# A change to a kernel

A Trainium2 kernel in raw Bass. Each change is traced through the code before it is run; then its result is given, and at the end why.

## The inputs

From the reference program:

~~~python
kernel_name = 'mk_adaln_ffn_d1_seqx_r2_87f809'
~~~

The reference program's inputs, by name, type and shape:

~~~text
x: float32 [32, 128, 2048]
cond_128: float32 [32, 128]
fside_S_0: float32 [128]
L0_cond_weight: float32 [128, 32, 9]
L0_cond_c_weight: float32 [128, 128]
L0_ffn_W_base: float32 [2048, 2048]
L0_ffn_b_base: float32 [2048]
L0_ffn_lora_A: float32 [16, 8, 2048]
L0_ffn_lora_B: float32 [16, 2048, 8]
L0_ffn_router_W: float32 [16, 2048]
L0_ffn_router_b: float32 [16]
L0_ffn_domain_prior: float32 [16]
L0_ffn_active: int32 [4]
~~~

## The kernel

This version passes the check below. Parts that the changes do not touch are left out, as marked.

~~~python
from contextlib import ExitStack
import concourse.bass as bass
from concourse import mybir
ALU = mybir.AluOpType
ACT = mybir.ActivationFunctionType
AX = mybir.AxisListType
F32 = mybir.dt.float32
F16 = mybir.dt.float16
BF16 = mybir.dt.bfloat16
I32 = mybir.dt.int32
ABSMAX = bass.bass_isa.ReduceOp.absmax
P = 128
N = 32
L = 2048
O = 2048
# ... lines 16 to 19 left out
M = L // R
TAP = K + R - 1
OC = 512
NOC = O // OC
KB = L // P
MB = M // P
E = 16
EA = 4
RK = 8
ZR = EA * RK
ZC = ZR + EA
SCALING = 16.0 / 8.0
EPS = 1e-12
EXPONENT = 0x7F800000
TOP = 2.0 ** 13
# ... lines 35 to 43 stand in the diff
        def sb(name, shape, dt):
            return ctx.enter_context(nc.sbuf_tensor(name, shape, dt))
        def sem(name):
            return ctx.enter_context(nc.semaphore(name))
        W16 = sb("W16", [P, (NOC * KB + LAG) * 2 * OC], F16)
        W32 = W16[:, :].bitcast(F32)
        xf = sb("xf", [P, G, M], F32)
        xh = sb("xh", [P, 2, G, M + 2], F16)
        hs = sb("hs", [P, 2, OC], F32)
# ... lines 53 to 65 stand in the diff
        cst = sb("cst", [P, 16], F32)
        cmx = sb("cmx", [P, 16], F32)
        wmx = sb("wmx", [P, NOC, KB], F32)
        junk = sb("junk", [P, 2, OC], BF16)
        wam = sb("wam", [P, NOC, 2], F32)
# ... lines 71 to 80 stand in the diff
        actf = sb("actf", [P, 4, EA], F32)
        jrow = sb("jrow", [P, EA], F32)
# ... lines 83 to 90 stand in the diff
        early = h16[:, 0, :, :, :].rearrange("p a k c -> p (a k c)").bitcast(F32)
        cT_sb = early[:, 0:N]
        cwT_sb = early[:, N:N + P]
        ctxn = early[0:N, 2 * P:3 * P]
        iot = early[:, 3 * P:4 * P]
        ioti = early[:, 4 * P:5 * P].bitcast(I32)
        cw_sb = early[:, 5 * P:5 * P + CG * K]
        late = W32[:, ((NOC - 1) * KB + LAG) * OC:(NOC * KB + LAG) * OC]
        A_raw = late[:, 0:L]
# ... lines 100 to 113 stand in the diff
        in_cw = sem("in_cw")
        in_A = sem("in_A")
        in_R = sem("in_R")
        in_B = sem("in_B")
        in_rb = sem("in_rb")
        in_b = sem("in_b")
# ... lines 120 to 126 stand in the diff
        prior_ready = sem("prior_ready")
        log_ready = sem("log_ready")
# ... lines 129 to 140 left out
        a_left = sem("a_left")
        a_max = sem("a_max")
        a_allmax = sem("a_allmax")
# ... lines 144 to 156 stand in the diff
        w_allmax = sem("w_allmax")
        w_scale = sem("w_scale")
# ... lines 159 to 162 left out
        xr_in = [sem("xr_in0"), sem("xr_in1")]
# ... lines 164 to 171 left out
        conv_done = sem("conv_done")
        bank_free = sem("bank_free")
# ... lines 174 to 179 stand in the diff
        z_ready = sem("z_ready")
# ... lines 181 to 193 stand in the diff
        def wraw(oc, kb, n=1):
            at = (oc * KB + kb + LAG) * OC
            return W32[:, at:at + n * OC]
        @block.sync
        def _(sp):
            def load_ctx(n):
                row = ctx_rows[n:n + 1, :] if isinstance(n, int) else ctx_rows[bass.ds(n, 1), :]
                sp.dma_start(ctxb[:, :], row.partition_broadcast(P)).then_inc(c_in, 16)
            def load_x(n):
                sp.wait_ge(x_hi, n)
                sp.wait_ge(x_lo, n)
                sp.dma_start(xf[:, :, :], xc[n]).then_inc(x_in, 16)
                load_ctx(n)
            def load_res(n, b):
                sp.dma_start(xres[:, b, :], xr[n]).then_inc(xr_in[b], 16)
            def load_w(oc):
                for q in range(4):
                    sp.dma_start(wraw(oc, 4 * q, 4), wt[oc, :, q * 4 * OC:(q + 1) * 4 * OC]).then_inc(in_W[oc][q], 16)
            sp.dma_start(cw_sb, cw).then_inc(in_cw, 16)
            sp.dma_start(xf[:, :, :], xc[0]).then_inc(x_in, 16)
            sp.wait_ge(t_zeroed, 1)
            for r in range(R):
                sp.dma_start(T32[r * CG:(r + 1) * CG, :, r * CG:(r + K) * CG], wconv).then_inc(in_T, 16)
            sp.dma_start(A_raw, loraA).then_inc(in_A, 16)
            sp.dma_start(R_raw, routerW).then_inc(in_R, 16)
            sp.dma_start(rbp[0:E, 0:2], router_bp).then_inc(in_rb, 16)
            sp.wait_ge(ctx_stored, 16)
            load_ctx(0)
# ... lines 222 to 254 stand in the diff
            with sp.Fori(2, N - 4, 2) as t:
                for b in range(2):
# ... lines 257 to 260 left out
            sp.wait_ge(out_done, 64 * N)
        @block.gpsimd
        def _(pool):
# ... lines 264 to 266 left out
            nc.gpsimd.memset(onesr[:, :], 1.0).then_inc(padded, 1)
            nc.gpsimd.memset(xh[:, :, :, 0:1], 0.0).then_inc(padded, 1)
# ... lines 269 to 276 stand in the diff
                pool.wait_ge(w_allmax, oc + 1)
            pool.wait_ge(c_max, 1)
            nc.gpsimd.partition_all_reduce(cmx[:, 8:11], cmx[:, 0:3], P, ABSMAX).then_inc(c_allmax, 1)
            pool.wait_ge(c_allmax, 1)
            pool.wait_ge(x_max, 1)
            nc.gpsimd.partition_all_reduce(amx[:, 1:2], amx[:, 0:1], P, ABSMAX).then_inc(x_allmax, 1)
            pool.wait_ge(x_allmax, 1)
            all_max(0)
# ... lines 285 to 299 stand in the diff
                pool.wait_ge(x_max, n + 1)
                pool.sem_inc(max_seen, 1)
                nc.gpsimd.partition_all_reduce(amx[:, 1:2], amx[:, 0:1], P, ABSMAX).then_inc(x_allmax, 1)
        @block.scalar
        def _(act):
            act.dma_start(acti[:, :], active.partition_broadcast(P)).then_inc(in_act, 16)
# ... lines 306 to 308 left out
            nc.scalar.copy(ctxn, Z[0:N, 0:P]).then_inc(ctx_left, 1)
            act.wait_ge(ctx_left, 1)
            act.dma_start(ctx_rows, ctxn).then_inc(ctx_stored, 16)
            def split_x(n, b):
                act.wait_ge(x_scale, n + 1)
                nc.scalar.activation(xh[:, 0, :, 1:M + 1], xf[:, :, :], ACT.Copy, scale=sc[:, b, 1:2]).then_inc(x_hi, 1)
            def split_h(n, b, mb):
                act.wait_ge(bank_free, 4 * n + mb + 1 + START_C)
                nc.scalar.activation(h16[:, b, 0, 4 * mb:4 * mb + 4, :].rearrange("p k c -> p (k c)"), hs[:, mb % 2, :],
                                     ACT.Copy, scale=sc[:, b, 2:3]).then_inc(h_hi, 1)
            def split_w(oc, kbs):
                act.wait_ge(w_scale, oc + 1)
                for kb in kbs:
                    if oc * KB + kb >= LAG:
                        act.wait_ge(w_lo, oc * KB + kb - LAG + 1)
                    nc.scalar.activation(wslot(oc, kb, 0), wraw(oc, kb), ACT.Copy, scale=wsc[:, oc, 0:1]).then_inc(w_hi, 1)
            summed = [0]
            def sum_w(oc, qs):
                for q in qs:
                    act.wait_ge(in_W[oc][q], 16)
                    for kb in range(4 * q, 4 * q + 4):
                        summed[0] += 1
                        if summed[0] > 2:
                            act.wait_ge(w_sum, summed[0] - 2)
                        nc.scalar.activation(junk[:, summed[0] % 2, :], wraw(oc, kb), ACT.Abs,
                                             accum_out=wmx[:, oc, kb:kb + 1]).then_inc(w_sum, 1)
            def exp(t):
                act.wait_ge(sm_step, SM_STEPS * t + 4)
# ... lines 337 to 343 stand in the diff
            split_x(0, 0)
            act.wait_ge(prior_ready, 1)
# ... lines 346 to 348 left out
            split_h(0, 0, 1)
            sum_w(0, [2, 3])
# ... lines 351 to 366 stand in the diff
            nc.scalar.activation(A16[:, :, ZR:ZC], AT32[:, :, ZR:ZC], ACT.Copy, scale=cst[:, 4:5]).then_inc(a_hi, 1)
            act.wait_ge(t_lo, 1)
            split_h(1, 1, 0)
# ... lines 370 to 385 stand in the diff
            exp(1)
            sum_w(2, [3])
            split_w(2, range(KB))
            sum_w(3, range(MAX_QUARTERS[3], 3))
# ... lines 390 to 414 left out
        def _(dve):
            step = [0]
            def link(ins):
                step[0] += 1
                ins.then_inc(dve_link, 1)
                dve.wait_ge(dve_link, step[0])
            nc.vector.memset(cmx[:, :], FLOOR).then_inc(y_free, START_Y)
            nc.vector.memset(tmp[:, :], 0.0).then_inc(bank_free, START_C)
# ... lines 423 to 425 left out
            link(nc.vector.tensor_tensor(actf[:, 2, :], actf[:, 0, :], actf[:, 1, :], ALU.add))
            link(nc.vector.tensor_scalar(actf[:, 3, :], actf[:, 2, :], 0.0, float(E - 1), ALU.max, ALU.min))
            dve.wait_ge(iotas, 2)
            link(nc.vector.tensor_scalar(jrow[:, :], actf[:, 3, :], float(RK), None, ALU.mult))
            nc.vector.tensor_copy(iot, ioti)
            link(nc.vector.tensor_copy(pcol[:, :], part[:, :]))
# ... lines 432 to 440 stand in the diff
                nc.vector.tensor_reduce(amx[:, 0:1], xf[:, :, :], AX.XY, ALU.max, apply_absolute_value=True).then_inc(x_max, 1)
            SCALE_STEPS = 5
            def scale_x(n, b):
                def wait(k):
                    dve.wait_ge(scale_step, SCALE_STEPS * n + k)
# ... lines 446 to 448 left out
                nc.vector.tensor_scalar(sc[:, b, 0:1], amx[:, 1:2], FLOOR, None, ALU.max).then_inc(scale_step, 1)
                wait(1)
# ... lines 451 to 453 left out
                nc.vector.tensor_scalar(tmp[:, 2:3], sc[:, b, 0:1], cmx[:, 10:11], cmx[:, 9:10], ALU.mult, ALU.add).then_inc(scale_step, 1)
                wait(2)
# ... lines 456 to 459 left out
                nc.vector.tensor_scalar(tmp[:, 4:5], tmp[:, 1:2], UNTOP, cst[:, 8:9], ALU.mult, ALU.mult).then_inc(scale_step, 1)
                wait(3)
                nc.vector.tensor_scalar(sc[:, b, 3:4], tmp[:, 3:4], TOP, None, ALU.mult).then_inc(scale_step, 1)
                nc.vector.tensor_scalar(tmp[:, 5:6], sc[:, b, 1:2], cst[:, 0:1], None, ALU.mult).then_inc(scale_step, 1)
                wait(5)
                nc.vector.tensor_tensor(sc[:, b, 2:3], tmp[:, 4:5], sc[:, b, 3:4], ALU.mult).then_inc(x_scale, 1)
            def split_x(n, b):
                dve.wait_ge(x_hi, n + 1)
                nc.vector.scalar_tensor_tensor(out=xh[:, 1, :, 1:M + 1], in0=xf[:, :, :], scalar=sc[:, b, 1:2],
                                               in1=xh[:, 0, :, 1:M + 1], op0=ALU.mult, op1=ALU.subtract).then_inc(x_lo, 1)
# ... lines 470 to 492 left out
            def make_scales(lo, hi):
                link(nc.vector.tensor_scalar(cmx[:, 8 + lo:8 + hi], cmx[:, 8 + lo:8 + hi], FLOOR, None, ALU.max))
                nc.vector.tensor_scalar(cst[:, lo:hi].bitcast(I32), cmx[:, 8 + lo:8 + hi].bitcast(I32), EXPONENT, EXPONENT,
                                        ALU.bitwise_and, ALU.bitwise_xor)
                link(nc.vector.tensor_scalar(cst[:, 8 + lo:8 + hi].bitcast(I32), cmx[:, 8 + lo:8 + hi].bitcast(I32), EXPONENT, None,
                                             ALU.bitwise_and))
                nc.vector.tensor_scalar(cst[:, 8 + lo:8 + hi], cst[:, 8 + lo:8 + hi], UNTOP, None, ALU.mult)
                return nc.vector.tensor_scalar(cst[:, lo:hi], cst[:, lo:hi], TOP, None, ALU.mult)
            def max_w(oc, qs):
                for q in qs:
                    dve.wait_ge(in_W[oc][q], 16)
                    nc.vector.tensor_reduce(wmx[:, oc, 4 * q:4 * q + 4], wraw(oc, 4 * q, 4).rearrange("p (k o) -> p k o", k=4), AX.X,
                                            ALU.max, apply_absolute_value=True).then_inc(w_qmax, 1)
            def scale_w(oc):
                maxed = sum(MAX_QUARTERS[0:oc + 1])
                dve.wait_ge(w_qmax, maxed)
                dve.wait_ge(w_sum, KB // 4 * (4 * (oc + 1) - maxed))
                nc.vector.tensor_reduce(wam[:, oc, 0:1], wmx[:, oc, :], AX.X, ALU.max).then_inc(w_max, 1)
# ... lines 511 to 514 left out
                link(nc.vector.tensor_scalar(wsc[:, oc, 1:2].bitcast(I32), wam[:, oc, 1:2].bitcast(I32), EXPONENT, None,
                                             ALU.bitwise_and))
                nc.vector.tensor_scalar(wsc[:, oc, 1:2], wsc[:, oc, 1:2], UNTOP, UNTOP, ALU.mult, ALU.mult)
                nc.vector.tensor_scalar(wsc[:, oc, 0:1], wsc[:, oc, 0:1], TOP, None, ALU.mult).then_inc(w_scale, 1)
            def low_w(oc, kbs):
                dve.wait_ge(w_scale, oc + 1)
                for kb in kbs:
# ... lines 522 to 532 stand in the diff
            max_x(0)
            dve.wait_ge(ctx_left, 1)
            nc.vector.tensor_reduce(cmx[0:N, 1:2], ctxn, AX.X, ALU.max, apply_absolute_value=True).then_inc(c_max, 1)
            dve.wait_ge(c_allmax, 1)
            make_scales(0, 3).then_inc(c_scale, 1)
# ... lines 538 to 540 left out
            nc.vector.tensor_scalar(rbp[0:E, 1:2], rbp[0:E, 1:2], EPS, None, ALU.add).then_inc(prior_ready, 1)
            dve.wait_ge(t_hi, 1)
            nc.vector.scalar_tensor_tensor(out=T16[:, 1, :, :], in0=T32, scalar=cst[:, 0:1],
                                           in1=T16[:, 0, :, :], op0=ALU.mult, op1=ALU.subtract).then_inc(t_lo, 1)
# ... lines 545 to 549 left out
            nc.vector.tensor_scalar(rpbc, rpbc, rbp[0:E, 3:4], None, ALU.add).then_inc(rpb_ready, 1)
# ... lines 551 to 559 left out
            low_w(0, range(KB // 2, 3 * KB // 4))
            scale_x(1, 1)
            scale_ctx(1)
            low_w(0, range(3 * KB // 4, KB))
            split_x(1, 1)
# ... lines 565 to 574 stand in the diff
            stage_h(1, 2)
            split_h(1, 1, 1)
            dve.wait_ge(a_hi, 2)
            nc.vector.scalar_tensor_tensor(out=A16[:, :, ZC:ZC + ZR], in0=AT32[:, :, 0:ZR], scalar=cst[:, 3:4],
                                           in1=A16[:, :, 0:ZR], op0=ALU.mult, op1=ALU.subtract).then_inc(a_lo, 1)
            nc.vector.scalar_tensor_tensor(out=A16[:, :, ZC + ZR:2 * ZC], in0=AT32[:, :, ZR:ZC], scalar=cst[:, 4:5],
                                           in1=A16[:, :, ZR:ZC], op0=ALU.mult, op1=ALU.subtract).then_inc(a_lo, 1)
# ... lines 582 to 592 stand in the diff
                def wait(k):
                    dve.wait_ge(sm_step, SM_STEPS * t + k)
                if not (isinstance(t, int) and t == 0):
                    dve.wait_ge(z_ready, t)
                dve.wait_ge(z_done, t + 1)
                nc.vector.tensor_scalar(yinv[:, b, 4:5], sc[:, b, 4:5], cst[:, 12:13], UNTOP, ALU.mult, ALU.mult)
                zb = bank[:, 0:2 * ZC]
                nc.vector.tensor_copy(zs[:, ZC:2 * ZC], zb[:, ZC:2 * ZC]).then_inc(sm_step, 1)
                wait(1)
                nc.vector.tensor_tensor(zs[:, 0:ZC], zb[:, 0:ZC], zs[:, ZC:2 * ZC], ALU.add).then_inc(sm_step, 1)
                wait(2)
                nc.vector.scalar_tensor_tensor(out=sm[:, 0:4], in0=zs[:, ZR:ZC], scalar=yinv[:, b, 4:5], in1=bias4[:, :],
                                               op0=ALU.mult, op1=ALU.add).then_inc(sm_step, 1)
                wait(3)
                nc.vector.tensor_reduce(sm[:, 4:5], sm[:, 0:4], AX.X, ALU.max, negate=True).then_inc(sm_step, 1)
                dve.wait_ge(sm_exp, t + 1)
                nc.vector.reciprocal(sm[:, 13:14], sm[:, 12:13]).then_inc(sm_step, 1)
# ... lines 610 to 687 stand in the diff
                    tile(t + b, b, True, True)
# ... lines 689 to 691 left out
        def _(pe):
            def conv(n, mb, free):
                pe.wait_ge(bank_free, free)
                for g in range(G):
                    o = C[mb % 2][:, g * P:(g + 1) * P]
                    for a in range(3):
                        for xp, wp in ((0, 0), (0, 1), (1, 0)):
                            mm = nc.tensor.matmul(o, xh[:, xp, g, mb * P + 2 - a:mb * P + 2 - a + P],
                                                  T16[:, wp, g, a * P:(a + 1) * P],
                                                  start=(a == 0 and xp == 0 and wp == 0), stop=(a == 2 and xp == 1))
                mm.then_inc(conv_done, 1)
            def z_products(b, kb, zbank):
                zb = zbank[:, 0:2 * ZC]
                nc.tensor.matmul(zb, h16[:, b, 0, kb, :], A16[:, kb, :], start=kb == 0, stop=False)
                return nc.tensor.matmul(zb[:, 0:ZC], h16[:, b, 1, kb, :], A16[:, kb, 0:ZC], start=False, stop=kb == KB - 1)
            def products(b, oc, bank, fresh=False, zbank=None):
                for kb in range(KB):
                    if fresh:
                        pe.wait_ge(w_lo, oc * KB + kb + 1)
# ... lines 711 to 729 stand in the diff
            nc.tensor.matmul(Z[0:N, 0:P], onesr[:, 0:N], biasr[:, :], start=False, stop=True).then_inc(ctx_made, 1)
            pe.wait_ge(sel_ready, 1)
            pe.wait_ge(in_A, 16)
            def picked(kb):
# ... lines 734 to 740 stand in the diff
            pe.wait_ge(t_lo, 1)
            pe.wait_ge(x_lo, 1)
            for mb in range(MB):
                conv(0, mb, mb + 1)
            pick_a(range(3 * KB // 4, KB))
            pe.wait_ge(in_R, 16)
            for kb in range(KB):
                mm = nc.tensor.matmul(picked(kb)[:, ZR:ZC], R_raw[:, kb * P:(kb + 1) * P], selr[0:E, :], start=True, stop=True)
            mm.then_inc(a_picked, 1)
# ... lines 750 to 757 stand in the diff
            pe.wait_ge(a_lo, 2)
            pe.wait_ge(bias4_left, 1)
# ... lines 760 to 825 stand in the diff
            tile(N - 2, 0, True)
            tile(N - 1, 1, False)
_OUT = (N, P, L)
def kernel(**inputs):
# ... lines 830 to 833 left out
    arrays = {
        "xc": i["x"].reshape(N, G, CG, M, R).transpose(0, 4, 2, 1, 3).reshape(N, P, G, M),
        "xr": i["x"],
        "wconv": i["L0_cond_weight"].reshape(G, CG, CG, K)[:, :, :, ::-1].transpose(2, 0, 3, 1).reshape(CG, G, K * CG),
        "ctx_w": np.concatenate([i["cond_128"].T, i["L0_cond_c_weight"].T], 1),
        "bias": i["fside_S_0"].reshape(1, P),
        "cw": i["L0_cond_weight"].reshape(P, CG * K),
        "wt": i["L0_ffn_W_base"].reshape(NOC, OC, MB, P, R).transpose(0, 3, 2, 4, 1).reshape(NOC, P, KB * OC),
# ... lines 842 to 848 stand in the diff
    arrays = {k: np.ascontiguousarray(v) for k, v in arrays.items()}
# ... lines 850 to 854 left out
~~~

## The check

Each version is built for the chip and then run in the instruction-level simulator with its race detector on. The run must end, and the outputs must be finite and agree with the reference within bounds. A version can fail by a data race, a semaphore race, a deadlock, NaN or inf, wrong values, a read of memory that it has not written, or a refusal by the build. The simulator fills memory that was never written with NaN and refuses most reads of bytes that still belong to an earlier tile. The race detector takes semaphore waits and drains, with what follows from them, as order. Queue order serves between TensorE's matmuls and transposes, except in the row-tile case below; on another engine it does not order a compute instruction's write after an earlier compute instruction's read, whatever the distance. It also counts as data races, when nothing orders them, two engines on one PSUM bank and 32-partition quadrant, reads included; two matmuls from different row tiles of one tiling mode into one bank and quadrant; and two Pool instructions in which different Q7 cores both read or both write the same 16 partitions, the cores being counted from each operand's start partition. A wait on an engine's compute instruction covers its earlier compute instructions. Most reads of SBUF or PSUM bytes last written under another tensor's name are refused, padding included.

## Change 1, to the kernel above

~~~diff
--- before.py
+++ after.py
@@ -35,9 +35,10 @@
 UNTOP = 2.0 ** -14
 FLOOR = 2.0 ** -40
 LAG = 4
+HUGE = 3e38
 START_C = 2
 START_Y = NOC
-SM_STEPS = 10
+SM_STEPS = 14
 def adaln_ffn(nc, xc, xr, wconv, ctx_w, bias, cw, wt, loraA, routerW, loraB, b_base, router_bp, active, out):
     ctx_rows = nc.dram_tensor("ctx_rows", (N, P), F32).ap()
     with ExitStack() as ctx:
@@ -53,13 +54,14 @@
         h16 = sb("h16", [P, 2, 2, KB, P], F16)
         T16 = sb("T16", [P, 2, G, TAP * CG], F16)
         A16 = sb("A16", [P, KB, 2 * ZC], F16)
-        Bs = sb("Bs", [P, 2, O], BF16)
+        B16 = sb("B16", [3 * ZR, O], F16)
+        biasb = sb("biasb", [P, O], F32)
         xres = sb("xres", [P, 2, O], F32)
         ctxb = sb("ctxb", [P, P], F32)
         ctxs = sb("ctxs", [P, P], F32)
-        identb = sb("identb", [P, P], BF16)
-        zcat = sb("zcat", [P, 2, 2 * P], BF16)
-        zT = sb("zT", [P, 2, 2 * P], BF16)
+        ident = sb("ident", [P, P], F16)
+        zcat = sb("zcat", [P, 2, P], F16)
+        zT = sb("zT", [P, 2, P], F16)
         sc = sb("sc", [P, 2, 8], F32)
         tmp = sb("tmp", [P, 8], F32)
         yinv = sb("yinv", [P, 2, 8], F32)
@@ -71,10 +73,10 @@
         wsc = sb("wsc", [P, NOC, 2], F32)
         amx = sb("amx", [P, 2], F32)
         zs = sb("zs", [P, 2 * ZC], F32)
-        zr = sb("zr", [P, 2, ZR], F32)
-        sm = sb("sm", [P, 24], F32)
-        sel = sb("sel", [P, ZR], F32)
-        selb = sb("selb", [P, ZR], BF16)
+        zr = sb("zr", [P, ZR], F32)
+        sm = sb("sm", [P, 26], F32)
+        sel = sb("sel", [P, 3 * ZR], F32)
+        picks = sb("picks", [P, 2], F32)
         selr = sb("selr", [P, EA], F32)
         acti = sb("acti", [P, EA], I32)
         part = sb("part", [P, 1], I32)
@@ -83,8 +85,6 @@
         pcol = sb("pcol", [P, 1], F32)
         rbp = sb("rbp", [P, 4], F32)
         bias4 = sb("bias4", [P, EA], F32)
-        braw = sb("braw", [P, 2, O // P], F32)
-        bpart = sb("bpart", [P, 3, O // P], BF16)
         onesr = sb("onesr", [1, P], F32)
         biasr = sb("biasr", [1, P], F32)
         T32 = h16[:, 1, :, :, :].rearrange("p a k c -> p (a k c)").bitcast(F32)[:, 0:G * TAP * CG].rearrange("p (g c) -> p g c", g=G)
@@ -100,14 +100,12 @@
         R_raw = late[0:E, L:2 * L]
         AT32 = late[:, 2 * L:2 * L + KB * ZC].rearrange("p (k c) -> p k c", k=KB)
         rpbc = late[0:E, 2 * L + KB * ZC:2 * L + KB * ZC + P]
-        BP = [late[:, 5 * L // 2 + i * O // 2:5 * L // 2 + (i + 1) * O // 2].bitcast(BF16) for i in range(3)]
         B_raw = xres[:, 1, :]
-        B_rest = xres[:, 0, :]
         Y = [ctx.enter_context(nc.psum_tensor(f"Y{i}", [P, OC], F32)) for i in range(NOC)]
         C = [ctx.enter_context(nc.psum_tensor(f"C{i}", [P, OC], F32)) for i in range(2)]
         Z = ctx.enter_context(nc.psum_tensor("Z", [P, OC], F32))
         Z1 = ctx.enter_context(nc.psum_tensor("Z1", [P, OC], F32))
-        Q = Z1[:, :].bitcast(BF16)
+        Q = Z1[:, :].bitcast(F16)
         in_act = sem("in_act")
         in_ctx = sem("in_ctx")
         in_T = sem("in_T")
@@ -120,7 +118,6 @@
         in_W = [[sem(f"in_W{i}_{q}") for q in range(4)] for i in range(NOC)]
         iotas = sem("iotas")
         padded = sem("padded")
-        bs_zeroed = sem("bs_zeroed")
         t_zeroed = sem("t_zeroed")
         dve_link = sem("dve_link")
         sel_ready = sem("sel_ready")
@@ -144,13 +141,12 @@
         a_scale = sem("a_scale")
         a_hi = sem("a_hi")
         a_lo = sem("a_lo")
-        b_part = sem("b_part")
-        b_rest = sem("b_rest")
-        bias_part = sem("bias_part")
-        bias_rows = sem("bias_rows")
         b_picked = sem("b_picked")
-        b_left = sem("b_left")
-        b_scaled = sem("b_scaled")
+        b_max = sem("b_max")
+        b_allmax = sem("b_allmax")
+        b_scale = sem("b_scale")
+        b_hi = sem("b_hi")
+        b_lo = sem("b_lo")
         w_sum = sem("w_sum")
         w_qmax = sem("w_qmax")
         w_max = sem("w_max")
@@ -174,6 +170,7 @@
         h_hi = sem("h_hi")
         h_lo = sem("h_lo")
         z_done = sem("z_done")
+        l_undo = sem("l_undo")
         first_undo = sem("first_undo")
         sm_step = sem("sm_step")
         sm_exp = sem("sm_exp")
@@ -181,13 +178,17 @@
         z_turned = sem("z_turned")
         zT_ready = sem("zT_ready")
         y_done = sem("y_done")
+        l_done = sem("l_done")
+        l_free = sem("l_free")
+        biased = sem("biased")
         y_free = sem("y_free")
         out_done = sem("out_done")
         block = ctx.enter_context(nc.Block())
         FIRST = [(0, 0), (1, 0), (0, 1), (1, 1), (0, 2), (1, 2), (0, 3), (1, 3)]
-        FIRST_BANK = {(0, 0): Y[0], (1, 0): C[0], (0, 1): Y[1], (1, 1): C[1], (0, 2): Y[2], (1, 2): Z, (0, 3): Y[3], (1, 3): Y[3]}
-        MAX_QUARTERS = [2, 2, 1, 1]
-        B_BANK = [(Y[2], Y[3]), (Y[1], Z1), (Y[2], Y[3]), (Y[1], C[1])]
+        L_FIRST = [C[0], C[1], Z, C[0], C[1], Z, Y[0], Y[1]]
+        L_BANK = [C[0], C[1], C[0], Z]
+        MAX_QUARTERS = [2, 1, 1, 1]
+        B_BANK = [Y[1], Z1, Y[2], Y[3]]
         def wslot(oc, kb, half):
             at = ((oc * KB + kb) * 2 + half) * OC
             return W16[:, at:at + OC]
@@ -222,33 +223,39 @@
             load_w(0)
             load_x(1)
             sp.dma_start(B_raw, loraB).then_inc(in_B, 16)
-            sp.dma_start(braw[:, 0, :], b_base).then_inc(in_b, 16)
+            sp.dma_start(biasb[:, :], b_base.partition_broadcast(P)).then_inc(in_b, 16)
             load_w(1)
             load_w(2)
+            load_res(0, 0)
+            sp.wait_ge(b_picked, NOC)
+            sp.wait_ge(b_max, 1)
+            load_res(1, 1)
             load_x(2)
             sp.wait_ge(a_lo, 2)
-            sp.wait_ge(b_picked, NOC)
             load_w(3)
-            load_res(0, 0)
-            load_res(1, 1)
-            def store(t, b, oc, left):
-                sp.wait_ge(y_free, left + START_Y)
+            load_x(3)
+            for t in range(2):
+                sp.wait_ge(y_free, START_Y + 7 + t)
+                sp.wait_ge(l_free, NOC * (t + 1))
+                sp.wait_ge(biased, t + 1)
+                for oc in range(NOC):
+                    sp.dma_start(out[t, :, oc * OC:(oc + 1) * OC], xres[:, t, oc * OC:(oc + 1) * OC]).then_inc(out_done, 16)
+                sp.wait_ge(out_done, 64 * (t + 1))
+                load_res(t + 2, t)
+            load_x(4)
+            def store(t, b, oc):
+                if oc < NOC - 1:
+                    sp.wait_ge(l_free, 4 * t + oc + 1)
+                else:
+                    sp.wait_ge(y_free, 4 * t + oc + 1 + START_Y)
                 sp.dma_start(out[t, :, oc * OC:(oc + 1) * OC], xres[:, b, oc * OC:(oc + 1) * OC]).then_inc(out_done, 16)
-            for i, (t, oc) in enumerate(FIRST):
-                if i == 7:
-                    load_x(3)
-                store(t, t, oc, i + 1)
-            load_x(4)
-            sp.wait_ge(out_done, 16 * len(FIRST))
-            load_res(2, 0)
-            load_res(3, 1)
             def tile(t, b, more_x, more_res):
-                store(t, b, 0, 4 * t + 1)
-                store(t, b, 1, 4 * t + 2)
+                store(t, b, 0)
+                store(t, b, 1)
                 if more_x:
                     load_x(t + 3)
-                store(t, b, 2, 4 * t + 3)
-                store(t, b, 3, 4 * t + 4)
+                store(t, b, 2)
+                store(t, b, 3)
                 if more_res:
                     sp.wait_ge(out_done, 64 * (t + 1))
                     load_res(t + 2, b)
@@ -269,8 +276,6 @@
             nc.gpsimd.memset(xh[:, :, :, M + 1:M + 2], 0.0).then_inc(padded, 1)
             nc.gpsimd.memset(zcat[:, :, :], 0.0).then_inc(padded, 1)
             pool.wait_ge(padded, 4)
-            nc.gpsimd.memset(Bs[ZR * 2:P, 1, :], 0.0).then_inc(bs_zeroed, 1)
-            pool.wait_ge(bs_zeroed, 1)
             def all_max(oc):
                 pool.wait_ge(w_max, oc + 1)
                 nc.gpsimd.partition_all_reduce(wam[:, oc, 1:2], wam[:, oc, 0:1], P, ABSMAX).then_inc(w_allmax, 1)
@@ -285,15 +290,12 @@
             pool.wait_ge(x_max, 2)
             nc.gpsimd.partition_all_reduce(amx[:, 1:2], amx[:, 0:1], P, ABSMAX).then_inc(x_allmax, 1)
             pool.wait_ge(x_allmax, 2)
-            pool.wait_ge(b_part, 1)
-            nc.gpsimd.tensor_tensor(B_rest, B_raw, BP[0], ALU.subtract).then_inc(b_rest, 1)
-            pool.wait_ge(b_rest, 1)
             pool.wait_ge(a_max, 1)
             nc.gpsimd.partition_all_reduce(cmx[:, 11:13], cmx[:, 3:5], P, ABSMAX).then_inc(a_allmax, 1)
             pool.wait_ge(a_allmax, 1)
-            pool.wait_ge(b_part, 2)
-            nc.gpsimd.tensor_tensor(BP[2], B_rest, BP[1], ALU.subtract).then_inc(b_rest, 1)
-            pool.wait_ge(b_rest, 2)
+            pool.wait_ge(b_max, 1)
+            nc.gpsimd.partition_all_reduce(cmx[:, 13:14], cmx[:, 5:6], P, ABSMAX).then_inc(b_allmax, 1)
+            pool.wait_ge(b_allmax, 1)
             for oc in range(1, NOC):
                 all_max(oc)
             with pool.Fori(2, N, 1) as n:
@@ -337,7 +339,7 @@
                 nc.scalar.activation(sm[:, 8:12], sm[:, 0:4], ACT.Exp, bias=sm[:, 4:5], accum_out=sm[:, 12:13]).then_inc(sm_exp, 1)
             def copy_zT(t, b, turned):
                 act.wait_ge(z_turned, turned)
-                nc.scalar.copy(zT[:, b, :], Q[:, b * 2 * P:(b + 1) * 2 * P]).then_inc(zT_ready, 1)
+                nc.scalar.copy(zT[:, b, :], Q[:, b * P:(b + 1) * P]).then_inc(zT_ready, 1)
             act.wait_ge(c_scale, 1)
             act.wait_ge(in_T, 16 * R)
             nc.scalar.activation(T16[:, 0, :, :], T32, ACT.Copy, scale=cst[:, 0:1]).then_inc(t_hi, 1)
@@ -351,16 +353,13 @@
             split_h(0, 0, 2)
             split_h(0, 0, 3)
             split_w(0, range(3 * KB // 4))
-            act.wait_ge(in_B, 16)
-            nc.scalar.copy(BP[0], B_raw).then_inc(b_part, 1)
             split_w(0, range(3 * KB // 4, KB))
             split_x(1, 1)
             act.wait_ge(a_picked, 3)
             for i in range(2):
                 nc.scalar.copy(AT32[:, i * KB // 2:(i + 1) * KB // 2, :],
                                Y[i + 1][:, 0:KB // 2 * ZC].rearrange("p (k c) -> p k c", c=ZC)).then_inc(a_left, 1)
-            act.wait_ge(b_rest, 1)
-            nc.scalar.copy(BP[1], B_rest).then_inc(b_part, 1)
+            sum_w(1, [1])
             sum_w(1, [2])
             act.wait_ge(a_scale, 1)
             nc.scalar.activation(A16[:, :, 0:ZR], AT32[:, :, 0:ZR], ACT.Copy, scale=cst[:, 3:4]).then_inc(a_hi, 1)
@@ -370,16 +369,11 @@
             split_h(1, 1, 1)
             split_h(1, 1, 2)
             split_h(1, 1, 3)
+            act.wait_ge(b_picked, NOC)
+            act.wait_ge(b_scale, 1)
             for oc in range(NOC):
-                act.wait_ge(b_picked, oc + 1)
-                o = slice(oc * OC, (oc + 1) * OC)
-                nc.scalar.mul(Bs[:, 0, o], B_BANK[oc][0][:, :], SCALING).then_inc(b_left, 1)
-                nc.scalar.mul(Bs[0:2 * ZR, 1, o], B_BANK[oc][1][0:2 * ZR, :], SCALING).then_inc(b_left, 1)
+                nc.scalar.activation(B16[:, oc * OC:(oc + 1) * OC], B_BANK[oc][0:3 * ZR, :], ACT.Copy, scale=cst[0:3 * ZR, 5:6]).then_inc(b_hi, 1)
             sum_w(1, [3])
-            act.wait_ge(bias_part, 1)
-            act.wait_ge(bs_zeroed, 1)
-            for i in range(3):
-                act.dma_start(Bs[2 * ZR + i:2 * ZR + i + 1, 1, :], bpart[:, i, :]).then_inc(bias_rows, 16)
             exp(0)
             split_w(1, range(KB))
             sum_w(2, range(MAX_QUARTERS[2], 3))
@@ -432,9 +426,11 @@
             for j in range(EA):
                 ins = nc.vector.tensor_scalar(sel[:, RK * j:RK * j + RK], iot[:, 0:RK], jrow[:, j:j + 1], None, ALU.add)
             link(ins)
-            link(nc.vector.tensor_scalar(sel[:, :], sel[:, :], pcol[:, 0:1], None, ALU.is_equal))
-            nc.vector.tensor_copy(selb[:, :], sel[:, :])
-            nc.vector.tensor_scalar(identb[:, :], iot, pcol[:, 0:1], None, ALU.is_equal)
+            link(nc.vector.tensor_scalar(sel[:, 0:ZR], sel[:, 0:ZR], pcol[:, 0:1], None, ALU.is_equal))
+            nc.vector.tensor_copy(sel[:, ZR:3 * ZR].rearrange("p (n c) -> p n c", n=2),
+                                  sel[:, 0:ZR].rearrange("p (o c) -> p o c", o=1).to_broadcast([P, 2, ZR]))
+            nc.vector.tensor_reduce(picks[:, 0:1], sel[:, 0:ZR], AX.X, ALU.max)
+            nc.vector.tensor_scalar(ident[:, :], iot, pcol[:, 0:1], None, ALU.is_equal)
             nc.vector.tensor_scalar(selr[:, :], actf[:, 3, :], pcol[:, 0:1], None, ALU.is_equal).then_inc(sel_ready, 1)
             def max_x(n):
                 dve.wait_ge(x_in, 16 * (n + 1))
@@ -522,11 +518,6 @@
                     dve.wait_ge(w_hi, oc * KB + kb + 1)
                     nc.vector.scalar_tensor_tensor(out=wslot(oc, kb, 1), in0=wraw(oc, kb), scalar=wsc[:, oc, 0:1],
                                                    in1=wslot(oc, kb, 0), op0=ALU.mult, op1=ALU.subtract).then_inc(w_lo, 1)
-            def scale_b(oc):
-                dve.wait_ge(b_left, 2 * NOC)
-                dve.wait_ge(bias_rows, 48)
-                nc.vector.tensor_scalar(Bs[:, :, oc * OC:(oc + 1) * OC], Bs[:, :, oc * OC:(oc + 1) * OC], wsc[:, oc, 0:1], None,
-                                        ALU.mult).then_inc(b_scaled, 1)
             dve.wait_ge(in_cw, 16)
             nc.vector.tensor_reduce(cmx[:, 0:1], cw_sb, AX.X, ALU.max, apply_absolute_value=True)
             nc.vector.tensor_reduce(cmx[:, 2:3], cw_sb, AX.X, ALU.add, apply_absolute_value=True)
@@ -565,10 +556,15 @@
             dve.wait_ge(a_left, 2)
             nc.vector.tensor_reduce(cmx[:, 3:4], AT32[:, :, 0:ZR], AX.XY, ALU.max, apply_absolute_value=True)
             nc.vector.tensor_reduce(cmx[:, 4:5], AT32[:, :, ZR:ZC], AX.XY, ALU.max, apply_absolute_value=True).then_inc(a_max, 1)
+            dve.wait_ge(in_B, 16)
+            link(nc.vector.tensor_reduce(picks[:, 1:2], B_raw, AX.X, ALU.max, apply_absolute_value=True))
+            nc.vector.tensor_scalar(cmx[:, 5:6], picks[:, 1:2], HUGE, picks[:, 0:1], ALU.min, ALU.mult).then_inc(b_max, 1)
             dve.wait_ge(a_allmax, 1)
             make_scales(3, 5).then_inc(a_scale, 1)
             stage_h(1, 0)
             stage_h(1, 1)
+            dve.wait_ge(b_allmax, 1)
+            make_scales(5, 6).then_inc(b_scale, 1)
             dve.wait_ge(bias4_made, 1)
             nc.vector.tensor_copy(bias4[:, :], Z[:, 0:EA]).then_inc(bias4_left, 1)
             split_h(1, 1, 0)
@@ -582,11 +578,11 @@
             stage_h(1, 3)
             split_h(1, 1, 2)
             split_h(1, 1, 3)
-            dve.wait_ge(in_b, 16)
-            link(nc.vector.tensor_copy(bpart[:, 0, :], braw[:, 0, :]))
-            link(nc.vector.tensor_tensor(braw[:, 1, :], braw[:, 0, :], bpart[:, 0, :], ALU.subtract))
-            link(nc.vector.tensor_copy(bpart[:, 1, :], braw[:, 1, :]))
-            nc.vector.tensor_tensor(bpart[:, 2, :], braw[:, 1, :], bpart[:, 1, :], ALU.subtract).then_inc(bias_part, 1)
+            for oc in range(NOC):
+                o = slice(oc * OC, (oc + 1) * OC)
+                dve.wait_ge(b_hi, oc + 1)
+                nc.vector.scalar_tensor_tensor(out=B16[ZR:2 * ZR, o], in0=B_BANK[oc][ZR:2 * ZR, :], scalar=cst[ZR:2 * ZR, 5:6],
+                                               in1=B16[ZR:2 * ZR, o], op0=ALU.mult, op1=ALU.subtract).then_inc(b_lo, 1)
             max_w(1, range(MAX_QUARTERS[1]))
             scale_w(1)
             def softmax(t, b, bank=Z):
@@ -610,78 +606,126 @@
                 wait(5)
                 nc.vector.tensor_scalar(sm[:, 16:20], sm[:, 8:12], sm[:, 13:14], cst[:, 11:12], ALU.mult, ALU.mult).then_inc(sm_step, 1)
                 wait(6)
-                nc.vector.tensor_tensor(zr[:, 0, :].rearrange("p (j r) -> p j r", j=EA), zs[:, 0:ZR].rearrange("p (j r) -> p j r", j=EA),
+                nc.vector.tensor_tensor(zr[:, :].rearrange("p (j r) -> p j r", j=EA), zs[:, 0:ZR].rearrange("p (j r) -> p j r", j=EA),
                                         sm[:, 16:20].rearrange("p (j o) -> p j o", o=1).to_broadcast([P, EA, RK]), ALU.mult).then_inc(sm_step, 1)
                 wait(7)
-                def put(at, n, src):
-                    return nc.vector.tensor_copy(zcat[:, b, at:at + n * ZR].rearrange("p (n c) -> p n c", n=n),
-                                                 src.rearrange("p (o c) -> p o c", o=1).to_broadcast([P, n, ZR]))
-                put(0, 3, zr[:, 0, :]).then_inc(sm_step, 1)
+                nc.vector.tensor_reduce(sm[:, 20:21], zr[:, :], AX.X, ALU.max, apply_absolute_value=True).then_inc(sm_step, 1)
                 wait(8)
-                nc.vector.tensor_tensor(zr[:, 1, :], zr[:, 0, :], zcat[:, b, 0:ZR], ALU.subtract).then_inc(sm_step, 1)
+                nc.vector.tensor_scalar(sm[:, 21:22], sm[:, 20:21], FLOOR, None, ALU.max).then_inc(sm_step, 1)
                 wait(9)
-                put(3 * ZR, 2, zr[:, 1, :]).then_inc(sm_step, 1)
+                nc.vector.tensor_scalar(sm[:, 22:23].bitcast(I32), sm[:, 21:22].bitcast(I32), EXPONENT, EXPONENT,
+                                        ALU.bitwise_and, ALU.bitwise_xor).then_inc(sm_step, 1)
+                nc.vector.tensor_scalar(sm[:, 23:24].bitcast(I32), sm[:, 21:22].bitcast(I32), EXPONENT, None, ALU.bitwise_and).then_inc(sm_step, 1)
                 wait(10)
-                nc.vector.tensor_copy(zcat[:, b, 6 * ZR:6 * ZR + 3], sc[:, b, 3:4].to_broadcast([P, 3]))
-                nc.vector.tensor_tensor(zcat[:, b, 5 * ZR:6 * ZR], zr[:, 1, :], zcat[:, b, 3 * ZR:4 * ZR], ALU.subtract).then_inc(z_ready, 1)
+                nc.vector.tensor_scalar(sm[:, 24:25], sm[:, 22:23], TOP, None, ALU.mult).then_inc(sm_step, 1)
+                wait(11)
+                nc.vector.tensor_scalar(sm[:, 25:26], sm[:, 23:24], UNTOP, cst[:, 13:14], ALU.mult, ALU.mult).then_inc(sm_step, 1)
+                wait(12)
+                nc.vector.tensor_scalar(zcat[:, b, 0:2 * ZR].rearrange("p (n c) -> p n c", n=2),
+                                        zr[:, :].rearrange("p (o c) -> p o c", o=1).to_broadcast([P, 2, ZR]), sm[:, 24:25], None,
+                                        ALU.mult).then_inc(sm_step, 1)
+                wait(13)
+                nc.vector.tensor_scalar(yinv[:, b, 5:6], sm[:, 25:26], sc[:, b, 4:5], UNTOP * SCALING, ALU.mult, ALU.mult).then_inc(l_undo, 1)
+                wait(14)
+                nc.vector.scalar_tensor_tensor(out=zcat[:, b, 2 * ZR:3 * ZR], in0=zr[:, :], scalar=sm[:, 24:25],
+                                               in1=zcat[:, b, 0:ZR], op0=ALU.mult, op1=ALU.subtract).then_inc(z_ready, 1)
             def leave(t, b, oc, bank, done):
                 dve.wait_ge(y_done, done)
                 nc.vector.scalar_tensor_tensor(out=xres[:, b, oc * OC:(oc + 1) * OC], in0=bank[:, :], scalar=yinv[:, b, oc:oc + 1],
                                                in1=xres[:, b, oc * OC:(oc + 1) * OC], op0=ALU.mult, op1=ALU.add).then_inc(y_free, 1)
-            def leave_first(done, number):
-                for i in range(done, done + number):
-                    t, oc = FIRST[i]
-                    leave(t, t, oc, FIRST_BANK[t, oc], i + 1)
+            def add_lora(t, b, oc, bank):
+                dve.wait_ge(l_done, 4 * t + oc + 1)
+                nc.vector.scalar_tensor_tensor(out=xres[:, b, oc * OC:(oc + 1) * OC], in0=bank[:, :], scalar=yinv[:, b, 5:6],
+                                               in1=xres[:, b, oc * OC:(oc + 1) * OC], op0=ALU.mult, op1=ALU.add).then_inc(l_free, 1)
+            def add_bias(b):
+                nc.vector.tensor_tensor(xres[:, b, :], xres[:, b, :], biasb[:, :], ALU.add).then_inc(biased, 1)
+            def first_undo_scales(oc):
+                dve.wait_ge(w_scale, oc + 1)
+                for t in range(2):
+                    nc.vector.tensor_scalar(yinv[:, t, oc:oc + 1], wsc[:, oc, 1:2], sc[:, t, 4:5], None, ALU.mult).then_inc(first_undo, 1)
+            def leave_first(i):
+                t, oc = FIRST[i]
+                dve.wait_ge(first_undo, 2 * (oc + 1))
+                leave(t, t, oc, Y[i % NOC], i + 1)
+            def add_lora_first(k):
+                add_lora(k // NOC, k // NOC, k % NOC, L_FIRST[k])
             dve.wait_ge(padded, 4)
             softmax(0, 0)
             low_w(1, range(KB))
             max_w(2, range(MAX_QUARTERS[2]))
             softmax(1, 1, Z1)
             scale_w(2)
-            low_w(2, range(KB))
             for oc in range(3):
-                scale_b(oc)
-            max_w(3, range(MAX_QUARTERS[3]))
+                first_undo_scales(oc)
             dve.wait_ge(xr_in[0], 16)
             dve.wait_ge(xr_in[1], 16)
+            leave_first(0)
+            leave_first(1)
+            low_w(2, range(KB))
+            leave_first(2)
+            max_w(3, range(MAX_QUARTERS[3]))
+            leave_first(3)
             scale_w(3)
-            dve.wait_ge(w_scale, NOC)
-            for t in range(2):
-                nc.vector.tensor_scalar(yinv[:, t, 0:4], wsc[:, :, 1], sc[:, t, 4:5], None, ALU.mult).then_inc(first_undo, 1)
-            low_w(3, range(KB))
-            scale_b(3)
+            first_undo_scales(3)
+            low_w(3, range(KB // 2))
+            leave_first(4)
+            dve.wait_ge(y_free, START_Y + 3)
+            add_lora_first(0)
+            add_lora_first(1)
+            dve.wait_ge(y_free, START_Y + 5)
+            add_lora_first(2)
+            low_w(3, range(KB // 2, KB))
             max_x(2)
-            dve.wait_ge(first_undo, 2)
-            leave_first(0, 1)
+            leave_first(5)
             scale_x(2, 0)
             scale_ctx(2)
-            leave_first(1, 3)
+            for k in (3, 4, 5):
+                if k == 4:
+                    dve.wait_ge(y_free, START_Y + 4)
+                add_lora_first(k)
             split_x(2, 0)
-            leave_first(4, 3)
+            dve.wait_ge(l_free, 4)
+            leave_first(6)
+            dve.wait_ge(y_free, START_Y + 7)
+            dve.wait_ge(l_free, 6)
+            add_bias(0)
             conv_half(2, 0, 0)
             conv_half(2, 0, 1)
             max_x(3)
             scale_x(3, 1)
             scale_ctx(3)
             split_x(3, 1)
-            leave_first(7, 1)
+            add_lora_first(6)
+            leave_first(7)
+            dve.wait_ge(y_free, START_Y + 8)
+            add_lora_first(7)
+            dve.wait_ge(l_free, 8)
+            add_bias(1)
             def tile(t, b, conv, split):
-                dve.wait_ge(y_free, 4 * t + START_Y)
+                dve.wait_ge(l_free, 4 * t)
                 nc.vector.tensor_scalar(yinv[:, b, 0:4], wsc[:, :, 1], sc[:, b, 4:5], None, ALU.mult)
                 softmax(t, b)
                 if conv:
                     conv_half(t + 1, 1 - b, 0)
+                dve.wait_ge(xr_in[b], 8 * (t - b) + 16)
+                add_bias(b)
+                dve.wait_ge(biased, t + 1)
+                leave(t, b, 0, Y[0], 4 * t + 1)
+                if conv:
                     conv_half(t + 1, 1 - b, 1)
+                leave(t, b, 1, Y[1], 4 * t + 2)
+                dve.wait_ge(y_free, 4 * t + 1 + START_Y)
+                add_lora(t, b, 0, L_BANK[0])
                 if split:
                     max_x(t + 2)
-                dve.wait_ge(xr_in[b], 8 * (t - b) + 16)
-                leave(t, b, 0, Y[0], 4 * t + 1)
-                leave(t, b, 1, Y[1], 4 * t + 2)
-                if split:
                     scale_x(t + 2, b)
                     scale_ctx(t + 2)
                     split_x(t + 2, b)
                 leave(t, b, 2, Y[2], 4 * t + 3)
+                dve.wait_ge(y_free, 4 * t + 3 + START_Y)
+                for oc in range(1, NOC):
+                    add_lora(t, b, oc, L_BANK[oc])
+                dve.wait_ge(l_free, 4 * t + 4)
                 leave(t, b, 3, Y[3], 4 * t + 4)
             with dve.Fori(2, N - 2, 2) as t:
                 for b in range(2):
@@ -711,19 +755,17 @@
                     hh, hl = h16[:, b, 0, kb, :], h16[:, b, 1, kb, :]
                     nc.tensor.matmul(bank[:, :], hh, wslot(oc, kb, 0), start=kb == 0, stop=False)
                     nc.tensor.matmul(bank[:, :], hh, wslot(oc, kb, 1), start=False, stop=False)
-                    nc.tensor.matmul(bank[:, :], hl, wslot(oc, kb, 0), start=False, stop=False)
+                    my = nc.tensor.matmul(bank[:, :], hl, wslot(oc, kb, 0), start=False, stop=kb == KB - 1)
                     if zbank is not None:
                         mm = z_products(b, kb, zbank)
+                my.then_inc(y_done, 1)
                 if zbank is not None:
                     mm.then_inc(z_done, 1)
-            def turn(t, b, ready):
+            def turn(b, ready):
                 pe.wait_ge(z_ready, ready)
-                for i in range(2):
-                    mm = nc.tensor.transpose(Q[:, (2 * b + i) * P:(2 * b + i + 1) * P], zcat[:, b, i * P:(i + 1) * P], identb[:, :])
-                mm.then_inc(z_turned, 1)
+                nc.tensor.transpose(Q[:, b * P:(b + 1) * P], zcat[:, b, :], ident[:, :]).then_inc(z_turned, 1)
             def lora(b, oc, bank):
-                nc.tensor.matmul(bank[:, :], zT[:, b, 0:P], Bs[:, 0, oc * OC:(oc + 1) * OC], start=False, stop=False)
-                nc.tensor.matmul(bank[:, :], zT[:, b, P:2 * P], Bs[:, 1, oc * OC:(oc + 1) * OC], start=False, stop=True).then_inc(y_done, 1)
+                nc.tensor.matmul(bank[:, :], zT[0:3 * ZR, b, :], B16[:, oc * OC:(oc + 1) * OC], start=True, stop=True).then_inc(l_done, 1)
             pe.wait_ge(in_ctx, 32)
             pe.wait_ge(padded, 1)
             nc.tensor.matmul(Z[0:N, 0:P], cT_sb, cwT_sb, start=True, stop=False)
@@ -734,7 +776,7 @@
                 return Y[1 + kb // 8][:, (kb % 8) * ZC:(kb % 8 + 1) * ZC]
             def pick_a(kbs):
                 for kb in kbs:
-                    mm = nc.tensor.matmul(picked(kb)[:, 0:ZR], A_raw[:, kb * P:(kb + 1) * P], sel[:, :], start=True, stop=True)
+                    mm = nc.tensor.matmul(picked(kb)[:, 0:ZR], A_raw[:, kb * P:(kb + 1) * P], sel[:, 0:ZR], start=True, stop=True)
                 mm.then_inc(a_picked, 1)
             pick_a(range(3 * KB // 4))
             pe.wait_ge(padded, 3)
@@ -750,8 +792,18 @@
             pe.wait_ge(rpb_ready, 1)
             pe.wait_ge(ctx_left, 1)
             nc.tensor.matmul(Z[:, 0:EA], rpbc, selr[0:E, :], start=True, stop=True).then_inc(bias4_made, 1)
+            def first(i, fresh=False):
+                t, oc = FIRST[i]
+                if i >= NOC:
+                    pe.wait_ge(y_free, i + 1)
+                products(t, oc, Y[i % NOC], fresh=fresh, zbank=Z1 if i == 1 else None)
             pe.wait_ge(h_lo, 4)
-            products(0, 0, FIRST_BANK[0, 0], fresh=True)
+            first(0, fresh=True)
+            pe.wait_ge(in_B, 16)
+            pe.wait_ge(a_left, 2)
+            for oc in range(NOC):
+                nc.tensor.matmul(B_BANK[oc][0:3 * ZR, :], sel[:, :], B_raw[:, oc * OC:(oc + 1) * OC],
+                                 start=True, stop=True).then_inc(b_picked, 1)
             pe.wait_ge(x_lo, 2)
             for mb in range(MB):
                 conv(1, mb, MB + mb + 1)
@@ -760,66 +812,62 @@
             for kb in range(KB):
                 mm = z_products(0, kb, Z)
             mm.then_inc(z_done, 1)
-            pe.wait_ge(b_rest, 2)
-            pe.wait_ge(a_left, 2)
-            for oc in range(NOC):
-                if oc >= 2:
-                    pe.wait_ge(b_left, 2 * (oc - 1))
-                if oc == 3:
-                    pe.wait_ge(bank_free, 2 * MB + START_C)
-                for bank, parts in zip(B_BANK[oc], ((0, 1, 2, 0), (1, 0))):
-                    for i, p in enumerate(parts):
-                        mm = nc.tensor.matmul(bank[i * ZR:(i + 1) * ZR, :], selb[:, :], BP[p][:, oc * OC:(oc + 1) * OC],
-                                              start=True, stop=True)
-                mm.then_inc(b_picked, 1)
             pe.wait_ge(h_lo, 8)
-            pe.wait_ge(bank_free, 2 * MB + START_C)
-            pe.wait_ge(b_left, 4)
-            products(1, 0, FIRST_BANK[1, 0], zbank=Z1)
-            pe.wait_ge(b_left, 2 * NOC)
-            products(0, 1, FIRST_BANK[0, 1], fresh=True)
-            products(1, 1, FIRST_BANK[1, 1])
-            turn(0, 0, 2)
-            turn(1, 1, 2)
-            products(0, 2, FIRST_BANK[0, 2], fresh=True)
+            pe.wait_ge(b_lo, 2)
+            first(1)
+            pe.wait_ge(b_lo, NOC)
+            first(2, fresh=True)
+            first(3)
+            turn(0, 2)
+            turn(1, 2)
+            first(4, fresh=True)
             pe.wait_ge(zT_ready, 2)
-            pe.wait_ge(b_scaled, 3)
-            for t, oc in FIRST[0:5]:
-                lora(t, oc, FIRST_BANK[t, oc])
-            products(1, 2, FIRST_BANK[1, 2])
-            lora(1, 2, FIRST_BANK[1, 2])
-            products(0, 3, FIRST_BANK[0, 3], fresh=True)
-            pe.wait_ge(b_scaled, 4)
-            lora(0, 3, FIRST_BANK[0, 3])
+            def lora_first(k):
+                if k >= 3:
+                    pe.wait_ge(l_free, k - 2)
+                lora(k // NOC, k % NOC, L_FIRST[k])
+            for k in (0, 1, 2):
+                lora_first(k)
+            first(5)
+            for k in (3, 4, 5):
+                lora_first(k)
+            first(6, fresh=True)
+            pe.wait_ge(y_free, START_Y + 6)
+            for k in (6, 7):
+                lora_first(k)
             pe.wait_ge(x_lo, 3)
-            pe.wait_ge(y_free, 4 + START_Y)
+            pe.wait_ge(l_free, 5)
             for mb in range(MB):
                 conv(2, mb, 2 * MB + mb + 1)
-            pe.wait_ge(y_free, 7 + START_Y)
-            products(1, 3, FIRST_BANK[1, 3])
-            lora(1, 3, FIRST_BANK[1, 3])
+            first(7)
             def tile(t, b, more):
                 def chunk(oc):
                     pe.wait_ge(y_free, 4 * t + oc + 1)
                     products(b, oc, Y[oc], zbank=Z if oc == 0 else None)
                 pe.wait_ge(h_lo, 4 * (t + 1))
+                pe.wait_ge(l_free, 4 * t)
                 chunk(0)
                 if more:
                     pe.wait_ge(x_lo, t + 2)
                     conv(t + 1, 0, 4 * (t + 1) + 1)
                     conv(t + 1, 1, 4 * (t + 1) + 2)
                 chunk(1)
-                turn(t, b, t + 1)
+                turn(b, t + 1)
                 if more:
                     conv(t + 1, 2, 4 * (t + 1) + 3)
                     conv(t + 1, 3, 4 * (t + 1) + 4)
                 pe.wait_ge(zT_ready, t + 1)
-                lora(b, 0, Y[0])
-                lora(b, 1, Y[1])
+                if more:
+                    pe.wait_ge(bank_free, START_C + 4 * (t + 1) + 3)
+                lora(b, 0, L_BANK[0])
                 chunk(2)
-                lora(b, 2, Y[2])
+                if more:
+                    pe.wait_ge(bank_free, START_C + 4 * (t + 1) + 4)
+                lora(b, 1, L_BANK[1])
+                pe.wait_ge(l_free, 4 * t + 1)
+                lora(b, 2, L_BANK[2])
+                lora(b, 3, L_BANK[3])
                 chunk(3)
-                lora(b, 3, Y[3])
             with pe.Fori(2, N - 2, 2) as t:
                 for b in range(2):
                     tile(t + b, b, True)
@@ -842,7 +890,7 @@
         "loraA": i["L0_ffn_lora_A"].reshape(E * RK, MB, P, R).transpose(0, 1, 3, 2).reshape(E * RK, L),
         "routerW": i["L0_ffn_router_W"].reshape(E, MB, P, R).transpose(0, 1, 3, 2).reshape(E, L),
         "loraB": i["L0_ffn_lora_B"].transpose(0, 2, 1).reshape(E * RK, O),
-        "b_base": i["L0_ffn_b_base"].reshape(P, O // P),
+        "b_base": i["L0_ffn_b_base"].reshape(1, O),
         "router_bp": np.stack([i["L0_ffn_router_b"], i["L0_ffn_domain_prior"]], 1),
         "active": i["L0_ffn_active"].reshape(1, EA),
     }
~~~

### Trace

1. The diff, in order.
- Constants: HUGE is added, SM_STEPS goes from 10 to 14.
- Tensors: Bs becomes B16 [96, O] F16 plus biasb [P, O] F32. ident, zcat, zT and Q become F16. zr loses a half, sm has 26 columns, sel has 96, picks is new, and selb, braw, bpart, BP and B_rest go.
- Semaphores: the bs_zeroed, b_part, b_rest, bias_part, bias_rows, b_left and b_scaled family goes. b_max, b_allmax, b_scale, b_hi, b_lo, l_undo, l_done, l_free and biased come.
- Tables: banks for the first tiles become Y[i % 4]; L_FIRST and L_BANK are new; MAX_QUARTERS[1] is 1; B_BANK is Y1, Z1, Y2, Y3.
- SP: biasb broadcast load on in_b, xres loads earlier, stores rearranged.
- Pool: an all-reduce of cmx 5 into 13 replaces the subtractions.
- ACT: BP copies and bias-row DMAs go, B16 activations and `sum_w(1, [1])` come.
- DVE: sel copies, picks, B scale, B16 low parts, longer softmax, add_lora, add_bias, new order of leaves.
- PE: y_done moves into products, one transpose per turn, LoRA products in banks of their own.
- Host: b_base becomes (1, O).

2. Does SM_STEPS = 14 match the increments? zs copy 1, add 2, sm[0:4] 3, negated max 4, reciprocal 5, sm16 6, zr 7, sm20 8, sm21 9, sm22 10, sm23 11, sm24 12, sm25 13, zcat high 14. `wait(11)` stands before sm25, which reads sm23; `wait(12)` before zcat, which reads sm24; `wait(13)` before yinv 5; `wait(14)` before the low part. Exp of t = 1 waits for 18. The count closes.

3. Are the scales right? The xor gives twice the reciprocal of the exponent value, and TOP * UNTOP is one half, so sm23 * UNTOP undoes sm24 and cst 13 undoes cst 5. zr keeps the scale of h, undone by sc4 * UNTOP; SCALING is applied once. zcat holds high, high, low and B16 holds high, low, high. That gives the three wanted products. Magnitudes stay below 2^15, within F16.

4. B16 operands. ACT reads PSUM partitions 0..95 and DVE 32..63, with `cst[ZR:2 * ZR, 5:6]` and B16 starting at 32 too, so the two SBUF inputs share a quadrant. DVE on bank oc waits for `b_hi, oc + 1`, while ACT is in another bank. PE enters Y1 and Z1 for first(1) after `b_lo, 2`, and Y2 after `b_lo, NOC`. The picks into Y1 and Y2 wait for `a_left, 2`. These close.

5. B_raw is xres[:, 1, :]. SP waits for b_picked 4 (PE reads) and b_max 1 (the DVE read) before `load_res(1, 1)`. Closed. cst 5 and 13 on DVE are behind b_scale, ACT and b_hi.

6. MAX_QUARTERS[1] = 1: scale_w(1) waits for w_qmax 3 and w_sum 4 * (8 - 3) = 20. ACT gives 8 + 4 + 4 + 4. For oc 3 the target is 4 * (16 - 5) = 44, which is 8 + 12 * 3. Closed.

7. First tiles. first(4) waits for y_free 5, which is leave_first(0) above the initial 4. first(6) waits for 7. lora 3, 4 and 5 wait for l_free 1, 2 and 3 before reusing C0, C1 and Z. lora 6 and 7 in Y0 and Y1 wait for y_free START_Y + 6. conv(2) waits for l_free 5, covering lora 0, 3 (C0) and 1, 4 (C1). xres chains: add_lora 0 and 1 after y_free START_Y + 3, 2 after + 5, 4 and 5 after + 4, and leave_first(6) after l_free 4. Closed.

8. Could ACT stall this prologue? DVE converts only eight blocks of weights 3 before `add_lora_first(0)`, which needs zT. If copy_zT followed the whole of split_w(3), ACT would block at kb = 12 on w_lo 57 while DVE had given 56. The place of copy_zT in ACT is left out, as are its `turned` arguments. Nothing is concluded from it.

9. A middle tile, t = 4, b = 0. PE waits for l_free 16, so Z, C0 and C1 are free. lora 0 in C0 waits for bank_free 2 + 20 + 3, lora 1 in C1 for + 4, lora 2 in C0 for l_free 17, and lora 3 in Z follows z_ready 5 through turn. DVE stages the second conv half before add_lora(0), so no cycle. leave 3 waits for l_free 20. SP stores chunks 0 to 2 on l_free 17, 18 and 19, chunk 3 on y_free 24. For the last tile the conv waits vanish with the convs, and l_free 4t still orders the banks. Closed.

10. SP prologue. load_x(3) needs x_lo 3, which DVE gives in split_x(2) before anything that needs stores. Store t = 0 waits for y_free START_Y + 7, l_free 4 and biased 1; t = 1 for 8, 8 and 2. out_done 64 is waited for with only four stores issued. Closed.

11. Space. Net growth is B16 + biasb - Bs = 4096 + 8192 - 8192 = 4096, less 1024 for zcat and zT, and the small tensors nearly cancel, so about 3 KiB. The total is not formed here, as the lines of K, R and G are left out, and no refusal is shown by it.

12. New reads: who writes biasb, and what orders the read? The writer is `sp.dma_start(biasb[:, :], b_base.partition_broadcast(P)).then_inc(in_b, 16)`. The reader is `nc.vector.tensor_tensor(xres[:, b, :], xres[:, b, :], biasb[:, :], ALU.add)` in add_bias. Before the change the bias load was guarded by `dve.wait_ge(in_b, 16)`, and the diff removes that line with the bpart block. No added line waits on in_b. Before add_bias(0) DVE waits for y_free START_Y + 7 and l_free 6; neither follows from the bias DMA.

13. Might another wait cover it? DVE waits for in_B, xr_in[0], xr_in[1], in_W and x_in, all of other DMAs from SP. The Trainium skill's page on DMA bandwidth and descriptors says that completion is not FIFO per issuing engine and that one DMA's full semaphore says nothing about an earlier one's data. SP itself never waits on in_b in the printed lines. The old wait stood on DVE, the only former reader of braw, so a second one in unchanged left-out DVE lines would have had no purpose. The DMA write and the DVE read have no order.

14. Weighing. The missing in_b wait holds on every schedule: even if the transfer lands long before, the detector takes only waits and drains as order. It is met at add_bias(0), the first read of biasb. The ACT order of step 8 stays open but rests on unseen lines. Arithmetic, counts and bank handovers closed. The forecast is a data race on biasb between the bias DMA and the first add_bias.

Verdict before the run: it fails with a data race (chance of passing: 6 in 100).

### Result

The version passed the check.

## Why change 1 passed

A near version failed with a data race:

~~~text
RaceCondition: Single-core race (core 0)
WRITE(xres) without proper synchronization with prior op READ(xres) which is DVE instruction #94, but this WRITE is only synchronized with DVE instructions through #90. The current op is SDMA packets on HWDGE queue of SP (qSPDynamicHW) engines 0,1,2,3,4,5,6,7,8,9,10,11,12,13,14,15 (#27 on engine 0).
Prior Instruction I-916 : DVE TensorReduce wait:S[in_B]>=16 out=[dt.float32@picks_set+1:[[2, 128], [1, 1]]] in=[dt.float32@xres_set+2048:[[4096, 128], [1, 2048]]] op=AluOpType.max axis=AxisListType.X apply_absolute_value=True  update:S[dve_link]++1
[cut]
~~~

From that version to this one:

~~~diff
--- before.py
+++ after.py
@@ -189,5 +189,5 @@
         L_BANK = [C[0], C[1], C[0], Z]
         MAX_QUARTERS = [2, 1, 1, 1]
-        B_BANK = [Y[2], Y[3], C[0], C[1]]
+        B_BANK = [Y[1], Z1, Y[2], Y[3]]
         def wslot(oc, kb, half):
             at = ((oc * KB + kb) * 2 + half) * OC
@@ -229,4 +229,5 @@
             load_res(0, 0)
             sp.wait_ge(b_picked, NOC)
+            sp.wait_ge(b_max, 1)
             load_res(1, 1)
             load_x(2)
@@ -238,11 +239,14 @@
                 sp.wait_ge(l_free, NOC * (t + 1))
                 sp.wait_ge(biased, t + 1)
-                sp.dma_start(out[t], xres[:, t, :]).then_inc(out_done, 64)
+                for oc in range(NOC):
+                    sp.dma_start(out[t, :, oc * OC:(oc + 1) * OC], xres[:, t, oc * OC:(oc + 1) * OC]).then_inc(out_done, 16)
                 sp.wait_ge(out_done, 64 * (t + 1))
                 load_res(t + 2, t)
             load_x(4)
             def store(t, b, oc):
-                sp.wait_ge(y_free, 4 * t + oc + 1 + START_Y)
-                sp.wait_ge(l_free, 4 * t + oc + 1)
+                if oc < NOC - 1:
+                    sp.wait_ge(l_free, 4 * t + oc + 1)
+                else:
+                    sp.wait_ge(y_free, 4 * t + oc + 1 + START_Y)
                 sp.dma_start(out[t, :, oc * OC:(oc + 1) * OC], xres[:, b, oc * OC:(oc + 1) * OC]).then_inc(out_done, 16)
             def tile(t, b, more_x, more_res):
@@ -681,4 +685,5 @@
                 add_lora_first(k)
             split_x(2, 0)
+            dve.wait_ge(l_free, 4)
             leave_first(6)
             dve.wait_ge(y_free, START_Y + 7)
@@ -809,4 +814,5 @@
             mm.then_inc(z_done, 1)
             pe.wait_ge(h_lo, 8)
+            pe.wait_ge(b_lo, 2)
             first(1)
             pe.wait_ge(b_lo, NOC)
~~~

The place most easily broken is `B_raw`, which is `xres[:, 1, :]`. DVE now reads all of it for the maximum into `picks[:, 1:2]`, while SP soon overwrites it with `load_res(1, 1)`. `sp.wait_ge(b_picked, NOC)` covers only the PE reads. `sp.wait_ge(b_max, 1)` covers the DVE one: `b_max` is raised by the `tensor_scalar` after the linked reduce. The near version lacked that wait. Its message names the TensorReduce, DVE #94, reading `xres_set+2048`, against an SP DMA write synchronized only through DVE #90.

The new `biasb` read has no wait on `in_b` in the printed code, yet it appears ordered. SP issues the bias load before `load_w(1)`. Each weight load covers 128 partitions, so by the Trainium skill's page on DMA bandwidth and descriptors it runs on all 16 engines. There each engine's semaphore write lands only after every earlier write from that engine. `max_w(1, range(MAX_QUARTERS[1]))` waits for the full 16 of `in_W[1][0]` on DVE, long before `add_bias(0)`. So the bias bytes have landed. That rule is the skill page's; the pass agrees with it, but no message states it for this pair.

On a chip. No chip run of this version is shown, and a pass in the simulator leaves that open.

The trace in hindsight. The forecast was wrong. Step 13 dismissed DVE's waits on `in_W`, `xr_in` and others because completion is "not FIFO per issuing engine". It took that as a rule for every pair of DMAs. The page's example is a later DMA on one engine, which says nothing of an earlier DMA's other 15. The same passage says the increment is strongly ordered behind all earlier writes of its engine.

The printed shapes decide it: `load_w` moves 128 partitions, so k = 16. `load_w(1)` follows `sp.dma_start(biasb[:, :], ...)` on SP, and `max_w` waits with `dve.wait_ge(in_W[oc][q], 16)`. Step 14 then called the race certain on every schedule, which falls with step 13. Step 12 is right that the old wait went and that none on `in_b` was added, but it compared only the waits just before `add_bias(0)`. Its clause that neither of those waits follows from the bias DMA is false: DVE raises those counts after its wait on `in_W[1][0]`, which by the same rule comes after the bias bytes. Step 5 correctly closed the near version's fault. The order left open in step 8 did not hang in this run.

To carry over. When a change drops a wait on a DMA's own semaphore, look for a wait for the full 16 of a DMA issued later on the same queue that uses all 16 engines, before calling the read unordered; a later DMA on another queue, or one that leaves out an engine that moved the bytes being read, gives no such cover. When a buffer that is reloaded gains a reader, check that the reload waits for that reader as well as the old ones.
